# A change to a kernel

A Trainium2 kernel in Tile. Each change is traced through the code before it is run; then its result is given, and at the end why.

## The inputs

The reference program's inputs, by name, type and shape:

~~~text
x: float32 [8, 512, 256]
itok_B_0_7: int32 [8]
condB_tauraws: float32 [8]
cond_256: float32 [8, 64]
condB_bn2: float32 [8]
cond_1024: float32 [8, 256]
L0_cond_weight: float32 [8, 256, 256]
L0_cond_bias: float32 [8, 256]
L0_attn_Wq: float32 [256, 256]
L0_attn_Wk: float32 [256, 256]
L0_attn_Wv: float32 [256, 256]
L0_attn_Wo: float32 [256, 256]
L0_attn_G1: float32 [256, 16]
L0_attn_G2: float32 [16, 256]
L0_attn_gamma: float32 [256]
L0_attn_beta: float32 [256]
L0_attn_theta: float32 [16, 1, 16]
L0_cond2_tau_ctx: float32 []
L0_cond2_Wg: float32 [256, 512]
L0_cond2_bg: float32 [256]
L0_cond2_Wn1: float32 [64, 256]
L0_cond2_bn1: float32 [64]
L0_cond2_Wsoma: float32 [256, 256]
L0_cond2_bsoma: float32 [256]
L0_cond2_Wtemp: float32 [256, 256]
L0_cond2_btemp: float32 [256]
L0_cond2_Wout: float32 [256, 256]
L0_cond2_gamma: float32 [256]
L0_cond2_beta: float32 [256]
L0_ffn_w_gate: float32 [1024, 256]
L0_ffn_w_up: float32 [1024, 256]
L0_ffn_w_down: float32 [256, 1024]
~~~

## The kernel

This version passes the check below. Parts that the changes do not touch are left out, as marked.

~~~python
import heapq
import math
from contextlib import ExitStack
import concourse.bass as bass
import concourse.tile as tile
from concourse import mybir
from concourse.masks import make_identity
from concourse._compat import with_exitstack
F32 = mybir.dt.float32
BF = mybir.dt.bfloat16
I32 = mybir.dt.int32
AF = mybir.ActivationFunctionType
ALU = mybir.AluOpType
AX = mybir.AxisListType
P = 128
EPS = 1e-5
MAGIC = 12582912.0
CH = 32
TWO_PI_1 = 6.28125
TWO_PI_2 = 0.001934051513671875
TWO_PI_3 = 1.2556659146e-06
INV_TWO_PI = 0.15915494309189535
HALF_PI = 1.5707963267948966
PI_BELOW = 3.1415925
class Job:
    def __init__(self, engine, rank, made, cost, late):
        self.engine, self.rank, self.made, self.cost, self.late = engine, rank, made, cost, late
        self.waits, self.then, self.done, self.start = 0, [], False, None
class Plan:
    MATMULS = {"ptr": 0.069, "po": 0.028, "pg": 0.125, "pgt": 0.26, "pm": 0.26}
    TABLES = {AF.Gelu: 1, AF.Silu: 2, AF.Exp: 3, AF.Ln: 4, AF.Sin: 5}
    HOP = 0.09
    def __init__(self):
        self.now = 0.0
        self.count = 0
        self.events = []
        self.rank = (0, 0)
        self.queue = []
        self.ready = {e: [] for e in ("vector", "scalar", "gpsimd", "sync")}
        self.busy = dict.fromkeys(("tensor", "vector", "scalar", "gpsimd", "sync"), False)
        self.order = {e: [] for e in self.busy}
        self.uses = {}
        self.pitch = {}
        self.before = {}
        self.table = 0
        self.port = {"vector": 0.0, "gpsimd": 0.0}
        self.tiling = None
        self.idle_from = self.warm = self.transfers = 0.0
    def span(self, ap):
        (row, rows), *rest = ap.ap
        pitch = self.pitch.get(ap.name, row)
        part, lo = divmod(ap.offset, pitch)
        return part, part + row // pitch * (rows - 1) + 1, lo, lo + sum(abs(step) * (n - 1) for step, n in rest) + 1
    def pending(self, ap, reads=False):
        p, q, lo, hi = self.span(ap)
        uses = self.uses[ap.name] = [u for u in self.uses.get(ap.name, ()) if not u[1].done]
        return [
            job for (a, b, c, d), job, write in uses if (write or reads) and a < q and p < b and c < hi and lo < d
        ]
    def left(self, tile):
        return all(u[1].done for u in self.uses.get(tile.name, ()))
    def follow(self, new, old):
        self.before[new.name] = [u[1] for u in self.uses.get(old.name, ()) if not u[1].done]
    def add(self, engine, op, args, kw, made):
        on_chip = lambda v: isinstance(v, bass.AP) and v.space != bass.MemoryType.DRAM
        outs = [v for v in (args[0] if args else kw["out"], kw.get("accum_out")) if isinstance(v, bass.AP)]
# ... lines 67 to 86 left out
        needs = {j for v in ins for j in self.pending(v)}
# ... lines 88 to 132 left out
        done = end + job.late
# ... lines 134 to 142 left out
        self.now, kind, _, what = heapq.heappop(self.events)
# ... lines 144 to 149 left out
        what.done = True
# ... lines 151 to 180 left out
    def keep(self, tc):
        info = mybir.DependencyInfo(mybir.DependencyClass.NoSync, mybir.DependencyReason.SCHED_ONLY)
        for engine in ("tensor", "vector", "scalar", "gpsimd"):
            for before, after in zip(self.order[engine], self.order[engine][1:]):
                tc.add_manual_dep(after.ins, before.ins.name, info, reason="order of issue")
class Engine:
    def __init__(self, plan, name, engine):
        self.plan, self.name, self.engine = plan, name, engine
    def __getattr__(self, op):
        issue = getattr(self.engine, op)
        def planned(*args, **kw):
            made = issue(*args, **kw)
            if op != "value_load":
                self.plan.add(self.name, op, args, kw, made)
            return made
        return planned
class Pool:
    def __init__(self, plan, pool, bufs):
        self.plan, self.pool, self.bufs, self.last = plan, pool, bufs, {}
    def tile(self, shape, dtype, tag=None, name=None):
        made = self.pool.tile(shape, dtype, tag=tag or name, name=name)
        self.plan.pitch[made.name] = math.prod(shape[1:])
        last = self.last.setdefault(tag or name, [])
        if len(last) == self.bufs:
            old = next((t for t in last if t.space == bass.MemoryType.PSUM and self.plan.left(t)), last[0])
            last.remove(old)
            self.plan.follow(made, old)
        last.append(made)
        return made
    def free(self, tag):
        last = self.last.get(tag, ())
        return self.bufs - len(last) + sum(self.plan.left(t) for t in last)
@with_exitstack
def adaln_attn_ffn_kernel(ctx: ExitStack, tc: tile.TileContext, a: dict, out: bass.AP):
    nc = tc.nc
    x = a["x"]
    B, T, C = x.shape
    NT = T // P
    KC = C // P
    NS = a["weightT"].shape[0]
    H, HD = 16, 16
    NG = 4
    D = a["blend"].shape[0]
    HN = a["wn1T"].shape[1]
    INNER = a["w_gateT"].shape[1]
    KI = INNER // P
    plan = Plan()
    engines = {n: Engine(plan, n, getattr(nc, n)) for n in ("tensor", "vector", "scalar", "gpsimd", "sync")}
    te, ve, ac, gp, sy = engines.values()
    def pool(name, bufs, **kw):
        return Pool(plan, ctx.enter_context(tc.tile_pool(name=name, bufs=bufs, **kw)), bufs)
    cp = pool("const", 1)
    ps = pool("ps", 4, space=bass.MemoryType.PSUM)
    ps_t = pool("ps_t", 1, space=bass.MemoryType.PSUM)
    p1, p2, p3, p4, p6 = (pool(f"p{n}", n) for n in (1, 2, 3, 4, 6))
    def bank(name, dtype=F32):
        return ps.tile([P, 512 if dtype == F32 else 1024], dtype, tag="ps", name=name)
    def four_banks(name):
        return ps_t.tile([P, 4, 512], F32, tag="ptr", name=name)
    def written(*aps):
        return not any(plan.pending(v) for v in aps)
    def needs(*aps, banks=1, four=False, when=lambda: True):
        return lambda: when() and written(*aps) and (ps_t.free("ptr") if four else ps.free("ps") >= banks)
    def paced(*aps):
        return lambda: written(*aps) and not plan.ready["vector"]
    ident = cp.tile([P, P], F32, name="ident")
    make_identity(nc, ident)
    ones = cp.tile([P, P], F32, name="ones")
    ve.memset(ones, 1.0)
    minus_half = cp.tile([P, 1], F32, name="minus_half")
    ve.memset(minus_half, -0.5)
    minus_magic = cp.tile([P, 1], F32, name="minus_magic")
    ve.memset(minus_magic, -MAGIC)
    causal = cp.tile([P, 64], F32, name="causal")
    for r in range(2):
        gp.affine_select(
            out=causal[64 * r : 64 * (r + 1), :],
            in_=ones[64 * r : 64 * (r + 1), :64],
            pattern=[[1, 64]],
# ... lines 260 to 264 left out
    own = cp.tile([P, 2, 2, HD], F32, name="own")
# ... lines 266 to 268 left out
    sid_t = cp.tile([1, B], I32, name="sid_t")
    sy.dma_start(sid_t, a["sid"].rearrange("(o n) -> o n", o=1))
    def load_input(b):
        xs = p4.tile([P, NT, C], F32, tag="x", name=f"x_{b}")
        sy.dma_start(xs, x[b].rearrange("(t p) c -> p t c", p=P))
        sid = sy.value_load(sid_t[0:1, b : b + 1], min_val=0, max_val=NS - 1)
        wt = p1.tile([P, KC, C], F32, tag="wt", name=f"wt_{b}")
        sy.dma_start(
            wt,
            a["weightT"].rearrange("s (k p) o -> s p k o", p=P)[bass.ds(sid, 1)].rearrange("s p k o -> (s p) k o"),
        )
        bt = p2.tile([P, KC], F32, tag="bt", name=f"bt_{b}")
        sy.dma_start(bt, a["biasT"][bass.ds(sid, 1)].rearrange("s p k -> (s p) k"))
        return xs, wt, bt
    first_input = load_input(0)
    def load_w(name, src, eng=None):
        rows, cols = src.shape
        t = cp.tile([P, rows // P, cols], F32, name=name)
        (eng or sy).dma_start(t, src.rearrange("(k p) n -> p k n", p=P))
        return t
    def load_row(name, src):
        t = cp.tile([P, src.shape[0]], F32, name=name)
        sy.dma_start(t, src.partition_broadcast(P))
        return t
    theta_c = cp.tile([P, NG], F32, name="theta_c")
    ac.dma_start(theta_c, a["theta_c"])
    wkv = cp.tile([P, KC, 2, C], F32, name="wkv")
# ... lines 296 to 298 left out
    wo = load_w("wo", a["wo"])
    g1 = cp.tile([P, KC, 32], F32, name="g1")
    ve.memset(g1, 0.0)
    sy.dma_start(g1[:, :, :HD], a["g1"].rearrange("(k p) n -> p k n", p=P))
    g2 = cp.tile([64, C], F32, name="g2")
# ... lines 304 to 306 left out
    gamma_a = load_row("gamma_a", a["gamma_a"])
    beta_a = load_row("beta_a", a["beta_a"])
    w = {}
    tau = p1.tile([P, D + 1], F32, tag="tau", name="tau")
    sy.dma_start(tau, a["taus"].partition_broadcast(P))
    blend = p1.tile([D, C], F32, tag="ends", name="blend")
    sy.dma_start(blend, a["blend"])
    raws = {}
    def load_raw(n, *places):
        rows, cols = a[n].shape
        half = rows // P // 2
        raws[n] = [
            place.tile([P, half * cols], F32, tag=tag, name=f"{n}_raw_{s}") for s, (place, tag) in enumerate(places)
        ]
        for s, raw in enumerate(raws[n]):
            sy.dma_start(
                raw.rearrange("p (k n) -> p k n", k=half), a[n].rearrange("(s k p) n -> s p k n", p=P, s=2)[s]
            )
# ... lines 325 to 328 left out
    w["wn2"] = cp.tile([P, D], F32, name="wn2")
    w["bn1"] = cp.tile([P, 1], F32, name="bn1")
# ... lines 331 to 334 left out
    for n in ("bsoma", "btemp"):
        w[n] = cp.tile([P, KC], F32, name=n)
# ... lines 337 to 341 left out
    for n in ("gamma_c", "beta_c"):
        w[n] = load_row(n, a[n])
    def chunk(t):
        return slice(t * P, (t + 1) * P)
    diag = p1.tile([P, NG, P], F32, tag="tgate", name="diag")
# ... lines 347 to 350 left out
    posn = p1.tile([P, NT], F32, tag="posn", name="posn")
    gp.iota(posn, pattern=[[P, NT]], base=0, channel_multiplier=1, allow_small_or_imprecise_dtypes=True)
    half_pi = cp.tile([P, 1], F32, name="half_pi")
    ve.memset(half_pi, HALF_PI)
    ang = p1.tile([P, NT, H * HD], F32, tag="og", name="ang")
    turns = p1.tile([P, NT, H * HD], F32, tag="x2T", name="turns")
    cs = cp.tile([P, NT, NG * P], F32, name="cs")
    cs_by_head = cs.rearrange("p t (h d e) -> p (t h) d e", e=2, d=HD)
    for tp in range(NT // 2):
# ... lines 360 to 368 left out
        angle, turn = ang[:, two].rearrange("p t m -> p (t m)"), turns[:, two].rearrange("p t m -> p (t m)")
        ve.tensor_scalar(turn, angle, INV_TWO_PI, MAGIC, ALU.mult, ALU.add)
        ve.tensor_scalar(turn, turn, -MAGIC, None, ALU.add)
        for part in (TWO_PI_1, TWO_PI_2, TWO_PI_3):
# ... lines 373 to 375 left out
        heads = slice(2 * tp * H, (2 * tp + 2) * H)
# ... lines 377 to 380 left out
    csT = cp.tile([P, NG, T], F32, name="csT")
    def turned_table():
        for g in range(NG):
            pt = bank(f"pcs_{g}")
            for t in range(NT):
                te.transpose(pt[:, t * P : (t + 1) * P], cs[:, t, g * P : (g + 1) * P], ident)
            ac.copy(csT[:, g, :], pt)
    vz_bufs = []
    for i in range(3):
        vz = cp.tile([P, 2, H // 2, 4, HD], F32, name=f"vz{i}")
        gp.memset(vz, 0.0)
        vz_bufs.append(vz)
    def layer_stats(src, mv_row):
        st = p3.tile([P, nc.vector.BN_STATS_DIM], F32, tag="bn", name="bn")
        ve.bn_stats(st, src)
        ve.bn_aggr(mv_row, st)
    def layer_rstd(mv, name):
        r = p2.tile([P, 2], F32, tag="rstd", name=name)
        gp.tensor_scalar(r, mv[:, :, 1], 4.0 * EPS, None, ALU.add)
        gp.tensor_tensor(r, r, minus_half.to_broadcast([P, 2]), ALU.pow)
        return r
    def attention(b, xs, wt, bt):
        x2s[b] = xs
        xT = p1.tile([P, KC, T], F32, tag="xT", name=f"xT_{b}")
        for k in range(KC):
            pt = bank(f"pxT_{b}_{k}")
            for t in range(NT):
                te.transpose(pt[:, chunk(t)], xs[:, t, chunk(k)], ident)
            ac.copy(xT[:, k, :], pt)
        yield needs(xT, wt, banks=2)
        yT = p1.tile([P, KC, T], F32, tag="yT", name=f"yT_{b}")
        for o in range(KC):
            py = bank(f"py_{b}_{o}")
            for k in range(KC):
                te.matmul(py, wt[:, k, chunk(o)], xT[:, k, :], start=k == 0, stop=k == KC - 1)
            ac.activation(yT[:, o, :], py, AF.Identity, bias=bt[:, o : o + 1])
        wt_free[0] = b + 1
        yield needs(yT, banks=2)
        kTs, qTs, vzs, toks = {}, {}, {}, {}
        def project(t):
            tp, u = divmod(t, 2)
            pkv = bank(f"pkv_{b}_{t}")
            for k in range(KC):
                te.matmul(
                    pkv, yT[:, k, chunk(t)], wkv[:, k].rearrange("p e c -> p (e c)"), start=k == 0, stop=k == KC - 1
                )
            sg = p2.tile([P, H, HD], F32, tag="sg", name=f"sg_{b}_{t}")
            ac.activation(sg.rearrange("p h d -> p (h d)"), pkv[:, :C], AF.Silu)
            if u == 0:
                vzs[tp] = vz_bufs[(b * (NT // 2) + tp) % len(vz_bufs)]
                kTs[tp] = p2.tile([P, NG, 2 * P], F32, tag="kT", name=f"kT_{b}_{tp}")
            ac.copy(vzs[tp][:, u, :, 0:4:3, :], pkv[:, C:].rearrange("p (a e d) -> p a e d", e=2, d=HD))
            toks[t] = tok = p3.tile([P, NG * P], F32, tag="tok", name=f"ktok_{b}_{t}")
            gp.tensor_mul(
                tok.rearrange("p (h d e) -> p h d e", e=2, d=HD),
                sg.unsqueeze(3).to_broadcast([P, H, HD, 2]),
                cs[:, t, :].rearrange("p (h d e) -> p h d e", e=2, d=HD),
            )
        sqT = p1.tile([P, KC, T], F32, tag="xT", name=f"sqT_{b}")
        def queries(o):
            pq = bank(f"pq_{b}_{o}")
            for k in range(KC):
                te.matmul(pq, wq[:, k, chunk(o)], yT[:, k, :], start=k == 0, stop=k == KC - 1)
            ac.activation(sqT[:, o, :], pq, AF.Silu)
        def doubled(tp):
            half = slice(2 * P * tp, 2 * P * (tp + 1))
            qTs[tp] = qT = p2.tile([P, NG, 2 * P], F32, tag="qT", name=f"qT_{b}_{tp}")
            for e in range(2):
                for s in range(2):
                    sy.dma_start(qT[e::2, s::2, :], sqT[64 * s : 64 * (s + 1), :, half])
            gp.tensor_mul(qT, qT, csT[:, :, half])
        total = [None]
        sts = {}
        def turn(t):
            tp, u = divmod(t, 2)
            pt = bank(f"pkT_{b}_{t}")
            for g in range(NG):
                te.transpose(pt[:, chunk(g)], toks[t][:, chunk(g)], ident)
            ac.copy(kTs[tp][:, :, chunk(u)], pt.rearrange("p (g n) -> p g n", n=P))
        def states(t, tok):
            tp, u = divmod(t, 2)
            pst = [bank(f"pst_{b}_{t}_{r}")[:, :P].rearrange("p (g f) -> p g f", g=NG) for r in range(2)]
            for g in range(NG):
                for r, hh in ((0, 0), (1, 1), (0, 1), (1, 0)):
                    rows = slice(64 * r, 64 * (r + 1))
                    cols = slice(P * g + 64 * hh, P * g + 64 * (hh + 1))
                    te.matmul(
                        pst[r][64 * hh : 64 * (hh + 1), g, :],
                        tok[rows, cols],
                        vzs[tp][rows, u, 2 * g + hh, 0:4:3, :],
                        start=True,
                        stop=True,
                    )
            for r in range(2):
                c = 2 * t + r
                if c:
                    sts[c] = p6.tile([P, NG, 2, 2 * HD], F32, tag="st", name=f"st_{b}_{c}")
                    gp.tensor_mul(
                        sts[c],
                        total[0].rearrange("p (g f) -> p g f", g=NG).unsqueeze(2).to_broadcast([P, NG, 2, 2 * HD]),
                        own.rearrange("p h e d -> p h (e d)").unsqueeze(1).to_broadcast([P, NG, 2, 2 * HD]),
                    )
                if c == 2 * NT - 1:
                    break
                new = p3.tile([P, P], F32, tag="total", name=f"total_{b}_{c}")
                src = pst[r].rearrange("p g f -> p (g f)")
                if c:
                    ve.tensor_add(new, src, total[0])
                else:
                    ve.tensor_copy(new, src)
                total[0] = new
        ets, aTs = {}, {}
        def energies(tp, hh):
            kT, qT = kTs[tp], qTs[tp]
            pes = [bank(f"pe_{b}_{tp}_{2 * hh + e}").rearrange("p (g u n) -> p g u n", g=NG, u=2) for e in range(2)]
            for g in range(NG):
                for u in range(2):
                    for e, r in ((0, 0), (1, 1), (0, 1), (1, 0)):
                        rows = slice(32 * (2 * hh + e), 32 * (2 * hh + e + 1))
                        at = slice(P * u + 64 * r, P * u + 64 * (r + 1))
                        te.matmul(
                            pes[e][64 * r : 64 * (r + 1), g, u, :], kT[rows, g, at], qT[rows, g, at], start=True, stop=True
                        )
            for e in range(2):
                et = p4.tile([P, NG, 2, 64], F32, tag="et", name=f"et_{b}_{tp}_{2 * hh + e}")
                ve.tensor_mul(
                    et.rearrange("p g u n -> p (g u) n"),
                    pes[e].rearrange("p g u n -> p (g u) n"),
                    causal.unsqueeze(1).to_broadcast([P, 2 * NG, 64]),
                )
                ets[tp, hh, e] = et
        def output(tp):
            qT, vz = qTs[tp], vzs[tp]
            po = [bank(f"po_{b}_{tp}_{r}")[:, :256].rearrange("p (h u n) -> p h u n", h=2, u=2) for r in range(2)]
            begun = set()
            def out(half, pair, u, r, *factors, last):
                q = 32 * pair
                te.matmul(po[r][q : q + 32, half, u, :], *factors, start=(r, q) not in begun, stop=last)
                begun.add((r, q))
            for u in range(2):
                for r in range(2):
                    c = 4 * tp + 2 * u + r
                    if c:
                        at = slice(P * u + 64 * r, P * u + 64 * (r + 1))
                        for half in range(2):
                            for pair in range(4):
                                g, hh = 2 * half + pair // 2, pair % 2
                                out(half, pair, u, r, sts[c][:, g, hh, :], qT[:, g, at], last=False)
            for half in range(2):
                for u in range(2):
                    for e in range(2):
                        for turn in range(2):
                            for pair in range(4):
                                g, hh, r = 2 * half + pair // 2, pair % 2, (pair + turn) % 2
                                rows = slice(64 * r, 64 * (r + 1))
                                out(
                                    half,
                                    pair,
                                    u,
                                    r,
                                    vz[rows, u, 2 * g + hh, 2 * e : 2 * e + 2, :].rearrange("p e d -> p (e d)"),
                                    ets[tp, hh, e][rows, g, u, :],
                                    last=half == 1 and u == 1 and e == 1,
                                )
            aTs[tp] = p2.tile([P, 2, 2 * P], F32, tag="aT", name=f"aT_{b}_{tp}")
            for r in range(2):
                ac.copy(aTs[tp].rearrange("p h (u r n) -> p h u r n", u=2, r=2)[:, :, :, r, :], po[r])
        def turned(t):
            yield needs(toks[t])
            turn(t)
            yield needs(toks[t], vzs[t // 2], banks=2)
            states(t, toks[t])
        project(0)
        yield needs(yT)
        queries(0)
        yield needs(yT)
        queries(1)
        if b == 0:
            yield needs(cs, banks=4)
            turned_table()
        doubled(0)
        yield needs(yT)
        project(1)
        yield from turned(0)
        yield needs(yT)
        project(2)
        yield needs(when=lambda: tail[b - 1])
        doubled(1)
        yield from turned(1)
        yield needs(kTs[0], qTs[0], banks=2)
        energies(0, 0)
        yield needs(yT)
        project(3)
        yield from turned(2)
        yield needs(kTs[0], qTs[0], banks=2)
        energies(0, 1)
        yield needs(ets[0, 1, 0], ets[0, 1, 1], sts[3], banks=2, when=lambda: done[b - 1, "attention"])
        output(0)
        gp.tensor_add(xs, xs, beta_a.unsqueeze(1).to_broadcast([P, NT, C]))
        yield from turned(3)
        yield needs(yT)
        pg = bank(f"pg_{b}")[:64, : T // 2]
        for tp in range(NT // 2):
            for k in range(KC):
                for u in range(2):
                    te.matmul(
                        pg[32 * u : 32 * (u + 1), chunk(tp)],
                        g1[:, k, :],
                        yT[:, k, chunk(2 * tp + u)],
                        start=k == 0,
                        stop=k == KC - 1,
                    )
        g1T = p1.tile([64, T // 2], F32, tag="g1T", name=f"g1T_{b}")
        ac.copy(g1T, pg)
        head[b] = True
        yield needs(kTs[1], qTs[1], banks=2)
        energies(1, 0)
        yield needs(g1T, banks=2)
        pgts = [bank(f"pgt_{b}_{r}").rearrange("p (u c) -> p u c", u=2) for r in range(2)]
        for tp in range(NT // 2):
            for u in range(2):
                rows = slice(32 * u, 32 * (u + 1))
                te.matmul(pgts[u][:, tp, :], g1T[rows, chunk(tp)], g2[rows, :], start=True, stop=True)
        gates = []
        for r in range(2):
            gate = p2.tile([P, 2, C], F32, tag="gate", name=f"gate_{b}_{r}")
            ac.activation(gate, pgts[r], AF.Tanh, scale=0.5)
            gates.append(gate)
        yield needs(kTs[1], qTs[1], banks=2)
        energies(1, 1)
        og = p1.tile([P, NT, C], F32, tag="og", name=f"og_{b}")
        for tp in range(NT // 2):
            t = 2 * tp
            if tp == 1:
                yield needs(ets[1, 1, 0], ets[1, 1, 1], sts[7], banks=2)
                output(1)
                tail[b] = True
            yield needs(aTs[tp])
            pw = bank(f"pw_{b}_{t}").rearrange("p (t c) -> p t c", t=2)
            for u in range(2):
                for k in range(KC):
                    te.matmul(
                        pw[:, u, :], aTs[tp][:, k, chunk(u)], wo[:, k, :], start=k == 0, stop=k == KC - 1
                    )
            mv = p2.tile([P, 2, 2], F32, tag="mv", name=f"mv_{b}_{t}")
            for u in range(2):
                ve.scalar_tensor_tensor(
                    og[:, t + u, :], gates[u][:, tp, :], 1.0, pw[:, u, :], ALU.add, ALU.mult
                )
                layer_stats(og[:, t + u, :], mv[:, u, :])
            rstd = layer_rstd(mv, f"rstd_a{b}_{t}")
            for u in range(2):
                ve.scalar_tensor_tensor(
                    og[:, t + u, :], og[:, t + u, :], mv[:, u, 0:1], gamma_a, ALU.subtract, ALU.mult
                )
                ve.scalar_tensor_tensor(
                    xs[:, t + u, :], og[:, t + u, :], rstd[:, u : u + 1], xs[:, t + u, :], ALU.mult, ALU.add
                )
            normed[b] = tp + 1
    def setup_cond2():
        ids = p1.tile([P, 1], I32, tag="ids", name="ids")
        gp.iota(ids, pattern=[[0, 1]], base=0, channel_multiplier=1)
        def of_ids(mask, scale, offset, name):
            part = p1.tile([P, 1], I32, tag="part", name=f"part_{name}")
            ve.tensor_scalar(part, ids, mask, None, ALU.bitwise_and)
            v = p1.tile([P, 1], F32, tag=name, name=name)
            ve.tensor_scalar(v, part, scale, offset, ALU.mult, ALU.add)
            return v
        place = of_ids(CH - 1, 1.0, 0.0, "place")
        left = of_ids(CH - 1, -1.0, float(CH - 1), "left")
        lag = p1.tile([P, CH], F32, tag="lag", name="lag")
        gp.iota(lag, pattern=[[1, CH]], base=0, channel_multiplier=0, allow_small_or_imprecise_dtypes=True)
        ve.tensor_scalar(lag, lag, place, None, ALU.subtract)
        within = p1.tile([P, CH], F32, tag="within", name="within")
        ve.tensor_scalar(within, lag, 0.0, None, ALU.is_ge)
# ... lines 656 to 662 left out
        own_trace = p1.tile([P, D], F32, tag="own_trace", name="own_trace")
        gp.iota(own_trace, pattern=[[1, D]], base=0, channel_multiplier=0, allow_small_or_imprecise_dtypes=True)
        ve.tensor_scalar(own_trace, own_trace, trace, None, ALU.is_equal)
        posn = p1.tile([P, T], F32, tag="tgate", name="posn")
# ... lines 667 to 674 left out
        behind = p1.tile([P, T], F32, tag="cq", name="behind")
# ... lines 676 to 678 left out
        w["tail"] = cp.tile([P, 4, D], F32, name="tail")
# ... lines 680 to 683 left out
        w["bw_c"] = cp.tile([P, KC, D], F32, name="bw_c")
        bw = w["bw_c"]
        red = p1.tile([P, KC], F32, tag="red", name="red")
# ... lines 687 to 689 left out
        nsp = cp.tile([P, D + 1], F32, name="nsp")
# ... lines 691 to 696 left out
        nsp_r = p1.tile([P, 1], F32, tag="nsp_r", name="nsp_r")
        ve.tensor_reduce(nsp_r, own_trace, AX.X, ALU.add)
        tails = p1.tile([P, D], F32, tag="tails", name="tails")
# ... lines 700 to 702 left out
        w["alpha"] = cp.tile([P, 1], F32, name="alpha")
        ac.activation(w["alpha"], nsp[:, D : D + 1], AF.Exp)
        ac.activation(tails, tails, AF.Exp)
        w["reach"] = cp.tile([P, T], F32, name="reach")
        ac.activation(w["reach"], posn, AF.Exp, scale=nsp_r)
        w["decay"] = cp.tile([P, D, CH], F32, name="decay")
# ... lines 709 to 712 left out
            gp.tensor_copy(w["tail"][rows, r, :], tails[rows, :])
# ... lines 714 to 719 left out
        many = p1.tile([P, KC, P // D, D], F32, tag="ends", name="many")
        ve.tensor_copy(many, bw.unsqueeze(2).to_broadcast([P, KC, P // D, D]))
        w["bw_r"] = cp.tile([P, C], F32, name="bw_r")
# ... lines 723 to 728 left out
        means = p1.tile([P, KC], F32, tag="means", name="means")
# ... lines 730 to 733 left out
    def setup_ffn():
        w["wstep"] = cp.tile([P, 3], F32, name="wstep")
        for i, n in enumerate(("w_gateT", "w_upT", "w_downT")):
# ... lines 737 to 739 left out
            sums = p2.tile([P, 2], F32, tag="sums", name=f"sums_{i}")
# ... lines 741 to 748 left out
            inv = p2.tile([P, 1], F32, tag="winv", name=f"winv_{i}")
            ve.reciprocal(inv, mean)
            q = cp.tile([P, rows // P, cols], BF, name=n)
# ... lines 752 to 759 left out
    def cond2(b, part, parts):
        n = NT // parts
        tiles = range(part * n, (part + 1) * n)
        x2 = x2s[b]
        if part == 0:
            own2[b] = dict(
                xT=p1.tile([P, KC * T], F32, tag="x2T", name=f"x2T_{b}"),
                cT=p1.tile([P, KC * T], F32, tag="cT", name=f"cT_{b}"),
            )
        o2 = own2[b]
        def mine(name):
            return o2[name][:, part * KC * n * P : (part + 1) * KC * n * P].rearrange("p (k n) -> p k n", k=KC)
        def made(name, pool, shape, dtype=F32, tag=None):
            if part == 0:
                o2[name] = pool.tile(shape, dtype, tag=tag or name, name=f"{name}_{b}")
            return o2[name]
        def at(t):
            return chunk(t - tiles[0])
        xT, cT = mine("xT"), mine("cT")
        for k in range(KC):
            pt = bank(f"px2T_{b}_{part}_{k}")[:, : n * P]
            for t in tiles:
                te.transpose(pt[:, at(t)], x2[:, t, chunk(k)], ident)
            ac.copy(xT[:, k, :], pt)
            before = o2["cT"][:, (k + 1) * n * P - 1 : (k + 1) * n * P] if part else 0.0
            ve.tensor_tensor_scan(
                cT[:, k, :], w["alpha"].to_broadcast([P, n * P]), xT[:, k, :], before, ALU.mult, ALU.add
            )
        scanned[b] = part + 1
        yield needs(xT)
        ph = bank(f"ph_{b}_{part}")[:, : n * P // 2]
        for k in range(KC):
            for s in range(2):
                te.matmul(
                    ph[HN * s : HN * (s + 1), :],
                    w["wn1T"][:, k, :],
                    xT[:, k, s * (n * P // 2) : (s + 1) * (n * P // 2)],
                    start=k == 0,
                    stop=k == KC - 1,
                )
        h1 = p1.tile([P, T // 2], F32, tag="h1", name=f"h1_{b}_{part}")[:, : n * P // 2]
        ac.activation(h1, ph, AF.Gelu, bias=w["bn1"])
        yield needs(xT)
        made("soma", p2, [P, KC * T])
        soma = mine("soma")
        for o in range(KC):
            pso = bank(f"pso_{b}_{part}_{o}")[:, : n * P]
            for k in range(KC):
                te.matmul(pso, w["wsomaT"][:, k, chunk(o)], xT[:, k, :], start=k == 0, stop=k == KC - 1)
            ac.activation(soma[:, o, :], pso, AF.Gelu, bias=w["bsoma"][:, o : o + 1])
            yield needs(xT) if o + 1 < KC else needs(h1, banks=2, when=lambda: blended[b - 1])
        mod = made("mod", p2, [P, NT, D])[:, tiles[0] : tiles[0] + n]
        pms = [
            bank(f"pm_{b}_{part}_{s}")[:, : n // 2 * D].rearrange("p (t d) -> p t d", d=D) for s in range(2)
        ]
        for t in range(n // 2):
            for s in range(2):
                rows = slice(HN * s, HN * (s + 1))
                te.matmul(pms[s][:, t, :], h1[rows, chunk(t)], w["wn2"][rows, :], start=True, stop=True)
        for s in range(2):
            ve.tensor_add(
                mod[:, s * (n // 2) : (s + 1) * (n // 2), :],
                pms[s],
                w["bn2"].unsqueeze(1).to_broadcast([P, n // 2, D]),
            )
        ac.activation(mod, mod, AF.Tanh, scale=0.5)
        ve.tensor_scalar(mod, mod, 0.5, 1.0, ALU.mult, ALU.add)
        modt = made("modt", p1, [P, NT, 4, D])[:, tiles[0] : tiles[0] + n]
        gp.tensor_mul(
            modt, mod.unsqueeze(2).to_broadcast([P, n, 4, D]), w["tail"].unsqueeze(1).to_broadcast([P, n, 4, D])
        )
        dms = []
        for d in range(0, D, 4):
            dm = made(f"dm{d}", p2, [P, NT, 4, CH], tag="dm")[:, tiles[0] : tiles[0] + n]
            gp.tensor_mul(
                dm,
                w["decay"][:, d : d + 4].unsqueeze(1).to_broadcast([P, n, 4, CH]),
                mod[:, :, d : d + 4].unsqueeze(3).to_broadcast([P, n, 4, CH]),
            )
            dms.append(dm)
# ... lines 840 to 869 left out
        rows = slice(32 * tiles[0], 32 * (tiles[-1] + 1))
        ve.tensor_mul(ends[rows, :], pc[rows, :], w["bw_r"][rows, :])
        yield needs(ends, banks=2, when=lambda: ended[b] == part and done[b - 1, "cond2"])
        made("tempT", p1, [P, KC * T], tag="c2")
        tempT = mine("tempT")
        rows = slice(0, 32 * (tiles[-1] + 1))
# ... lines 876 to 885 left out
        ended[b] = part + 1
# ... lines 887 to 911 left out
        for o in range(KC):
# ... lines 913 to 922 left out
            gate = p1.tile([P, T], F32, tag="tgate", name=f"tgate_{b}_{part}_{o}")[:, : n * P]
            ac.activation(gate, pgt, AF.Tanh, bias=w["btemp"][:, o : o + 1], scale=0.5)
            ve.scalar_tensor_tensor(soma[:, o, :], gate, 1.0, soma[:, o, :], ALU.add, ALU.mult)
        yield needs(soma, when=lambda: begun[b - 1, "ffn"])
# ... lines 927 to 932 left out
        for t in tiles[::2]:
# ... lines 934 to 937 left out
            squares = p2.tile([P, 2], F32, tag="squares", name=f"squares_{b}_{t}")
# ... lines 939 to 945 left out
            rstd = p2.tile([P, 2], F32, tag="rstd_c", name=f"rstd_{b}_{t}")
# ... lines 947 to 968 left out
    def act_scales(amax, shape, name):
        ve.tensor_scalar(amax, amax, 1e-5, 1.0 / 127.0, ALU.max, ALU.mult)
        inv = p2.tile(shape, F32, tag="inv" + name[0], name=name)
        ve.reciprocal(inv, amax)
        return inv
    def ffn(b):
# ... lines 975 to 977 left out
        def inner(t):
            h = p2.tile([P, INNER], F32, tag="h", name=f"h_{b}_{t}")
# ... lines 980 to 993 left out
            hmax = p2.tile([P, 1], F32, tag="hmax", name=f"hmax_{b}_{t}")
            ve.tensor_reduce(hmax, h, AX.X, ALU.max, apply_absolute_value=True)
            hinv = act_scales(hmax, [P, 1], f"h_inv_{b}_{t}")
            hstep = p2.tile([P, 1], F32, tag="hstep", name=f"hstep_{b}_{t}")
            ve.tensor_scalar(hstep, hmax, w["wstep"][:, 2:3], None, ALU.mult)
            ve.tensor_scalar(h, h, hinv, MAGIC, ALU.mult, ALU.add)
            hq = p2.tile([P, INNER], BF, tag="hq", name=f"hq_{b}_{t}")
            ac.activation(hq, h, AF.Identity, bias=minus_magic)
            hqT = p2.tile([P, KI, P], BF, tag="hqT", name=f"hqT_{b}_{t}")
# ... lines 1003 to 1005 left out
        for t in range(NT):
# ... lines 1007 to 1009 left out
            yield needs(hqT)
            pd = bank(f"pd_{b}_{t}")[:, :C]
            for k in range(KI):
                te.matmul(pd, hqT[:, k, :], w["w_downT"][:, k, :], start=k == 0, stop=k == KI - 1)
            res = p2.tile([P, C], F32, tag="res", name=f"res_{b}_{t}")
            ve.scalar_tensor_tensor(res, pd, hstep, x2[:, t, :], ALU.mult, ALU.add)
            sy.dma_start(out[b, chunk(t), :], res)
    x2s, cqs, own2 = {}, {}, {}
    passed, blended, normed = {-1: True}, {-1: True}, dict.fromkeys(range(B), 0)
    for b in range(B):
        passed[b] = blended[b] = False
    scanned, ended, quantized = dict.fromkeys(range(B), 0), dict.fromkeys(range(B), 0), dict.fromkeys(range(B), 0)
    loaded = {0: first_input}
    wt_free = [0]
    head, tail, begun, done = {}, {}, {}, {}
    for b in range(-1, B):
        head[b] = tail[b] = b < 0
        for what in ("attention", "cond2", "ffn"):
            begun[b, what] = done[b, what] = b < 0
    done[0, "setup_cond2"] = done[0, "setup_ffn"] = False
    running = {}
    following = {"load": 1, "attention": 0, "cond2": 0, "ffn": 0}
    def start(rank, b, what, parts, ready):
        running[rank] = [ready, b, what, parts]
    def first(b, part, parts):
        x2 = x2s[b][:, part * NT // parts : (part + 1) * NT // parts]
        return needs(x2, banks=2, when=lambda: scanned[b] == part and normed[b] * parts > 2 * part)
    start((4, 0), 0, "setup_cond2", setup_cond2(), paced(blend, tau))
    start((4, 1), 0, "setup_ffn", setup_ffn(), paced())
    while True:
        b = following["load"]
        if b < B and wt_free[0] >= b and (b < 3 or done[max(b - 4, 0), "ffn"]):
            plan.rank = (3, b)
            loaded[b] = load_input(b)
            following["load"] += 1
        b = following["attention"]
        if b < B and b in loaded and head[b - 1]:
            start((3, b), b, "attention", attention(b, *loaded[b]), needs(loaded[b][0], banks=2))
            following["attention"] += 1
        b = following["cond2"]
        if b < B and normed[b] >= (2 if b + 1 < B else 1) and passed[b - 1] and done[0, "setup_cond2"] and done[0, "setup_ffn"]:
            parts = 1 if b + 1 < B else 2
            for part in range(parts):
                start((2, b, part), b, ("cond2", part), cond2(b, part, parts), first(b, part, parts))
            following["cond2"] += 1
        b = following["ffn"]
        if b < B and quantized[b] and done[b - 1, "ffn"]:
            start((1, b), b, "ffn", ffn(b), lambda: True)
            following["ffn"] += 1
        ripe = [] if plan.queue else [r for r in sorted(running) if running[r][0]()]
        if ripe:
            plan.rank = ripe[0]
            _, b, what, parts = running[ripe[0]]
            ready = next(parts, None)
            if ready is None:
                done[b, what] = True
                if what == ("cond2", 1 if b + 1 == B else 0):
                    done[b, "cond2"] = True
                del running[ripe[0]]
            else:
                running[ripe[0]][0] = ready
        elif plan.events:
# ... lines 1072 to 1076 left out
def kernel(**inputs):
# ... lines 1078 to 1081 left out
    L = "L0_"
# ... lines 1083 to 1120 left out
    for name, v in laid.items():
        v = np.ascontiguousarray(v)
        arrays[f"in_{name}_dram"] = v
        aps[name] = nc.dram_tensor(f"in_{name}_dram", v.shape, mybir.dt.from_np(v.dtype), kind="ExternalInput").ap()
    shape = i["x"].shape
    out = nc.dram_tensor("out_0_dram", shape, F32, kind="ExternalOutput").ap()
# ... lines 1127 to 1131 left out
~~~

## The check

Each version is built for the chip and then run in the instruction-level simulator with its race detector on. The run must end, and the outputs must be finite and agree with the reference within bounds. A version can fail by a data race, a semaphore race, a deadlock, NaN or inf, wrong values, a read of memory that it has not written, or a refusal by the build. The simulator fills memory that was never written with NaN and refuses most reads of bytes that still belong to an earlier tile. Tile gives a tile its slot at its first write; tiles of one tag take their slots in the order in which the code first writes them, while other ready work may be reordered; a deadlock over slots is found when the kernel is built. The race detector takes semaphore waits and drains, with what follows from them, as order. Queue order serves between TensorE's matmuls and transposes, except in the row-tile case below; on another engine it does not order a compute instruction's write after an earlier compute instruction's read, whatever the distance. It also counts as data races, when nothing orders them, two engines on one PSUM bank and 32-partition quadrant, reads included; two matmuls from different row tiles of one tiling mode into one bank and quadrant; and two Pool instructions in which different Q7 cores both read or both write the same 16 partitions, the cores being counted from each operand's start partition. A wait on an engine's compute instruction covers its earlier compute instructions. Most reads of SBUF or PSUM bytes last written under another tensor's name are refused, padding included.

## Change 1, to the kernel above

~~~diff
--- before.py
+++ after.py
@@ -27,7 +27,7 @@
         self.engine, self.rank, self.made, self.cost, self.late = engine, rank, made, cost, late
         self.waits, self.then, self.done, self.start = 0, [], False, None
 class Plan:
-    MATMULS = {"ptr": 0.069, "po": 0.028, "pg": 0.125, "pgt": 0.26, "pm": 0.26}
+    MATMULS = {"ptr": 0.069, "pe": 0.0248, "po": 0.028, "pg": 0.125, "pgt": 0.26, "pm": 0.26}
     TABLES = {AF.Gelu: 1, AF.Silu: 2, AF.Exp: 3, AF.Ln: 4, AF.Sin: 5}
     HOP = 0.09
     def __init__(self):
@@ -232,7 +232,7 @@
     cp = pool("const", 1)
     ps = pool("ps", 4, space=bass.MemoryType.PSUM)
     ps_t = pool("ps_t", 1, space=bass.MemoryType.PSUM)
-    p1, p2, p3, p4, p6 = (pool(f"p{n}", n) for n in (1, 2, 3, 4, 6))
+    p1, p2, p3, p4, p7 = (pool(f"p{n}", n) for n in (1, 2, 3, 4, 7))
     def bank(name, dtype=F32):
         return ps.tile([P, 512 if dtype == F32 else 1024], dtype, tag="ps", name=name)
     def four_banks(name):
@@ -428,7 +428,6 @@
             ac.activation(sg.rearrange("p h d -> p (h d)"), pkv[:, :C], AF.Silu)
             if u == 0:
                 vzs[tp] = vz_bufs[(b * (NT // 2) + tp) % len(vz_bufs)]
-                kTs[tp] = p2.tile([P, NG, 2 * P], F32, tag="kT", name=f"kT_{b}_{tp}")
             ac.copy(vzs[tp][:, u, :, 0:4:3, :], pkv[:, C:].rearrange("p (a e d) -> p a e d", e=2, d=HD))
             toks[t] = tok = p3.tile([P, NG * P], F32, tag="tok", name=f"ktok_{b}_{t}")
             gp.tensor_mul(
@@ -456,6 +455,8 @@
             pt = bank(f"pkT_{b}_{t}")
             for g in range(NG):
                 te.transpose(pt[:, chunk(g)], toks[t][:, chunk(g)], ident)
+            if u == 0:
+                kTs[tp] = p2.tile([P, NG, 2 * P], F32, tag="kT", name=f"kT_{b}_{tp}")
             ac.copy(kTs[tp][:, :, chunk(u)], pt.rearrange("p (g n) -> p g n", n=P))
         def states(t, tok):
             tp, u = divmod(t, 2)
@@ -474,7 +475,7 @@
             for r in range(2):
                 c = 2 * t + r
                 if c:
-                    sts[c] = p6.tile([P, NG, 2, 2 * HD], F32, tag="st", name=f"st_{b}_{c}")
+                    sts[c] = p7.tile([P, NG, 2, 2 * HD], F32, tag="st", name=f"st_{b}_{c}")
                     gp.tensor_mul(
                         sts[c],
                         total[0].rearrange("p (g f) -> p g f", g=NG).unsqueeze(2).to_broadcast([P, NG, 2, 2 * HD]),
@@ -490,25 +491,27 @@
                     ve.tensor_copy(new, src)
                 total[0] = new
         ets, aTs = {}, {}
-        def energies(tp, hh):
+        def energies(tp):
             kT, qT = kTs[tp], qTs[tp]
-            pes = [bank(f"pe_{b}_{tp}_{2 * hh + e}").rearrange("p (g u n) -> p g u n", g=NG, u=2) for e in range(2)]
+            pes = four_banks(f"pe_{b}_{tp}").rearrange("p j (g u n) -> p j g u n", g=NG, u=2)
             for g in range(NG):
                 for u in range(2):
-                    for e, r in ((0, 0), (1, 1), (0, 1), (1, 0)):
-                        rows = slice(32 * (2 * hh + e), 32 * (2 * hh + e + 1))
-                        at = slice(P * u + 64 * r, P * u + 64 * (r + 1))
-                        te.matmul(
-                            pes[e][64 * r : 64 * (r + 1), g, u, :], kT[rows, g, at], qT[rows, g, at], start=True, stop=True
-                        )
-            for e in range(2):
-                et = p4.tile([P, NG, 2, 64], F32, tag="et", name=f"et_{b}_{tp}_{2 * hh + e}")
+                    for turn in range(2):
+                        for j in range(4):
+                            r = (j + turn) % 2
+                            rows = slice(32 * j, 32 * (j + 1))
+                            at = slice(P * u + 64 * r, P * u + 64 * (r + 1))
+                            te.matmul(
+                                pes[64 * r : 64 * (r + 1), j, g, u, :], kT[rows, g, at], qT[rows, g, at], start=True, stop=True
+                            )
+            for hh in range(2):
+                et = p2.tile([P, 2, NG, 2, 64], F32, tag="et", name=f"et_{b}_{tp}_{hh}")
                 ve.tensor_mul(
-                    et.rearrange("p g u n -> p (g u) n"),
-                    pes[e].rearrange("p g u n -> p (g u) n"),
-                    causal.unsqueeze(1).to_broadcast([P, 2 * NG, 64]),
+                    et.rearrange("p e g u n -> p (e g u) n"),
+                    pes[:, 2 * hh : 2 * hh + 2].rearrange("p e g u n -> p (e g u) n"),
+                    causal.unsqueeze(1).to_broadcast([P, 4 * NG, 64]),
                 )
-                ets[tp, hh, e] = et
+                ets[tp, hh] = et
         def output(tp):
             qT, vz = qTs[tp], vzs[tp]
             po = [bank(f"po_{b}_{tp}_{r}")[:, :256].rearrange("p (h u n) -> p h u n", h=2, u=2) for r in range(2)]
@@ -539,7 +542,7 @@
                                     u,
                                     r,
                                     vz[rows, u, 2 * g + hh, 2 * e : 2 * e + 2, :].rearrange("p e d -> p (e d)"),
-                                    ets[tp, hh, e][rows, g, u, :],
+                                    ets[tp, hh][rows, e, g, u, :],
                                     last=half == 1 and u == 1 and e == 1,
                                 )
             aTs[tp] = p2.tile([P, 2, 2 * P], F32, tag="aT", name=f"aT_{b}_{tp}")
@@ -550,6 +553,46 @@
             turn(t)
             yield needs(toks[t], vzs[t // 2], banks=2)
             states(t, toks[t])
+        gates = []
+        ready = {"energies": 0, "gates": False}
+        def heads():
+            for tp in range(NT // 2):
+                yield needs(
+                    kTs.get(tp, xs),
+                    qTs.get(tp, xs),
+                    four=True,
+                    when=lambda: ready["energies"] > tp and written(kTs[tp], qTs[tp]) and done[b - 1, "heads"],
+                )
+                energies(tp)
+                yield needs(ets[tp, 0], ets[tp, 1], sts[4 * tp + 3], banks=2)
+                output(tp)
+                outputs[b] = tp + 1
+                if tp == 0:
+                    gp.tensor_add(xs, xs, beta_a.unsqueeze(1).to_broadcast([P, NT, C]))
+                    og = p1.tile([P, NT, C], F32, tag="og", name=f"og_{b}")
+                yield needs(aTs[tp], when=lambda: ready["gates"])
+                t = 2 * tp
+                pw = bank(f"pw_{b}_{t}").rearrange("p (t c) -> p t c", t=2)
+                for u in range(2):
+                    for k in range(KC):
+                        te.matmul(
+                            pw[:, u, :], aTs[tp][:, k, chunk(u)], wo[:, k, :], start=k == 0, stop=k == KC - 1
+                        )
+                mv = p2.tile([P, 2, 2], F32, tag="mv", name=f"mv_{b}_{t}")
+                for u in range(2):
+                    ve.scalar_tensor_tensor(
+                        og[:, t + u, :], gates[u][:, tp, :], 1.0, pw[:, u, :], ALU.add, ALU.mult
+                    )
+                    layer_stats(og[:, t + u, :], mv[:, u, :])
+                rstd = layer_rstd(mv, f"rstd_a{b}_{t}")
+                for u in range(2):
+                    ve.scalar_tensor_tensor(
+                        og[:, t + u, :], og[:, t + u, :], mv[:, u, 0:1], gamma_a, ALU.subtract, ALU.mult
+                    )
+                    ve.scalar_tensor_tensor(
+                        xs[:, t + u, :], og[:, t + u, :], rstd[:, u : u + 1], xs[:, t + u, :], ALU.mult, ALU.add
+                    )
+                normed[b] = tp + 1
         project(0)
         yield needs(yT)
         queries(0)
@@ -558,26 +601,22 @@
         if b == 0:
             yield needs(cs, banks=4)
             turned_table()
+        yield needs(when=lambda: outputs[b - 1] == 2) if 0 else needs(yT)
         doubled(0)
-        yield needs(yT)
         project(1)
         yield from turned(0)
         yield needs(yT)
         project(2)
-        yield needs(when=lambda: tail[b - 1])
-        doubled(1)
         yield from turned(1)
-        yield needs(kTs[0], qTs[0], banks=2)
-        energies(0, 0)
+        ready["energies"] = 1
+        start((1.5, b, 1), b, "heads", heads(), lambda: True)
         yield needs(yT)
         project(3)
+        yield needs(when=lambda: outputs[b - 1] == 2)
+        doubled(1)
         yield from turned(2)
-        yield needs(kTs[0], qTs[0], banks=2)
-        energies(0, 1)
-        yield needs(ets[0, 1, 0], ets[0, 1, 1], sts[3], banks=2, when=lambda: done[b - 1, "attention"])
-        output(0)
-        gp.tensor_add(xs, xs, beta_a.unsqueeze(1).to_broadcast([P, NT, C]))
         yield from turned(3)
+        ready["energies"] = 2
         yield needs(yT)
         pg = bank(f"pg_{b}")[:64, : T // 2]
         for tp in range(NT // 2):
@@ -593,50 +632,17 @@
         g1T = p1.tile([64, T // 2], F32, tag="g1T", name=f"g1T_{b}")
         ac.copy(g1T, pg)
         head[b] = True
-        yield needs(kTs[1], qTs[1], banks=2)
-        energies(1, 0)
-        yield needs(g1T, banks=2)
+        yield needs(g1T, banks=2, when=lambda: done[b - 1, "heads"])
         pgts = [bank(f"pgt_{b}_{r}").rearrange("p (u c) -> p u c", u=2) for r in range(2)]
         for tp in range(NT // 2):
             for u in range(2):
                 rows = slice(32 * u, 32 * (u + 1))
                 te.matmul(pgts[u][:, tp, :], g1T[rows, chunk(tp)], g2[rows, :], start=True, stop=True)
-        gates = []
         for r in range(2):
             gate = p2.tile([P, 2, C], F32, tag="gate", name=f"gate_{b}_{r}")
             ac.activation(gate, pgts[r], AF.Tanh, scale=0.5)
             gates.append(gate)
-        yield needs(kTs[1], qTs[1], banks=2)
-        energies(1, 1)
-        og = p1.tile([P, NT, C], F32, tag="og", name=f"og_{b}")
-        for tp in range(NT // 2):
-            t = 2 * tp
-            if tp == 1:
-                yield needs(ets[1, 1, 0], ets[1, 1, 1], sts[7], banks=2)
-                output(1)
-                tail[b] = True
-            yield needs(aTs[tp])
-            pw = bank(f"pw_{b}_{t}").rearrange("p (t c) -> p t c", t=2)
-            for u in range(2):
-                for k in range(KC):
-                    te.matmul(
-                        pw[:, u, :], aTs[tp][:, k, chunk(u)], wo[:, k, :], start=k == 0, stop=k == KC - 1
-                    )
-            mv = p2.tile([P, 2, 2], F32, tag="mv", name=f"mv_{b}_{t}")
-            for u in range(2):
-                ve.scalar_tensor_tensor(
-                    og[:, t + u, :], gates[u][:, tp, :], 1.0, pw[:, u, :], ALU.add, ALU.mult
-                )
-                layer_stats(og[:, t + u, :], mv[:, u, :])
-            rstd = layer_rstd(mv, f"rstd_a{b}_{t}")
-            for u in range(2):
-                ve.scalar_tensor_tensor(
-                    og[:, t + u, :], og[:, t + u, :], mv[:, u, 0:1], gamma_a, ALU.subtract, ALU.mult
-                )
-                ve.scalar_tensor_tensor(
-                    xs[:, t + u, :], og[:, t + u, :], rstd[:, u : u + 1], xs[:, t + u, :], ALU.mult, ALU.add
-                )
-            normed[b] = tp + 1
+        ready["gates"] = True
     def setup_cond2():
         ids = p1.tile([P, 1], I32, tag="ids", name="ids")
         gp.iota(ids, pattern=[[0, 1]], base=0, channel_multiplier=1)
@@ -786,7 +792,7 @@
                 cT[:, k, :], w["alpha"].to_broadcast([P, n * P]), xT[:, k, :], before, ALU.mult, ALU.add
             )
         scanned[b] = part + 1
-        yield needs(xT)
+        yield needs(xT, when=lambda: modulated[b] == part)
         ph = bank(f"ph_{b}_{part}")[:, : n * P // 2]
         for k in range(KC):
             for s in range(2):
@@ -816,6 +822,7 @@
             for s in range(2):
                 rows = slice(HN * s, HN * (s + 1))
                 te.matmul(pms[s][:, t, :], h1[rows, chunk(t)], w["wn2"][rows, :], start=True, stop=True)
+        modulated[b] = part + 1
         for s in range(2):
             ve.tensor_add(
                 mod[:, s * (n // 2) : (s + 1) * (n // 2), :],
@@ -1011,20 +1018,20 @@
             pd = bank(f"pd_{b}_{t}")[:, :C]
             for k in range(KI):
                 te.matmul(pd, hqT[:, k, :], w["w_downT"][:, k, :], start=k == 0, stop=k == KI - 1)
-            res = p2.tile([P, C], F32, tag="res", name=f"res_{b}_{t}")
+            res = p1.tile([P, C], F32, tag="res", name=f"res_{b}_{t}")
             ve.scalar_tensor_tensor(res, pd, hstep, x2[:, t, :], ALU.mult, ALU.add)
             sy.dma_start(out[b, chunk(t), :], res)
     x2s, cqs, own2 = {}, {}, {}
     passed, blended, normed = {-1: True}, {-1: True}, dict.fromkeys(range(B), 0)
     for b in range(B):
         passed[b] = blended[b] = False
-    scanned, ended, quantized = dict.fromkeys(range(B), 0), dict.fromkeys(range(B), 0), dict.fromkeys(range(B), 0)
+    scanned, modulated, ended, quantized = (dict.fromkeys(range(B), 0) for _ in range(4))
     loaded = {0: first_input}
     wt_free = [0]
-    head, tail, begun, done = {}, {}, {}, {}
+    head, outputs, begun, done = {}, {}, {}, {}
     for b in range(-1, B):
-        head[b] = tail[b] = b < 0
-        for what in ("attention", "cond2", "ffn"):
+        head[b], outputs[b] = b < 0, 2 * (b < 0)
+        for what in ("attention", "heads", "cond2", "ffn"):
             begun[b, what] = done[b, what] = b < 0
     done[0, "setup_cond2"] = done[0, "setup_ffn"] = False
     running = {}
@@ -1043,7 +1050,7 @@
             loaded[b] = load_input(b)
             following["load"] += 1
         b = following["attention"]
-        if b < B and b in loaded and head[b - 1]:
+        if b < B and b in loaded and head[b - 1] and outputs[b - 1]:
             start((3, b), b, "attention", attention(b, *loaded[b]), needs(loaded[b][0], banks=2))
             following["attention"] += 1
         b = following["cond2"]
~~~

### Trace

1. Hunks in order.
- `MATMULS` gains `"pe"`: a cost figure.
- `p6` becomes `p7`.
- The `kT` tile() call leaves `project`.
- It lands in `turn`, under `u == 0`.
- Tag `st` gets 7 slots.
- `energies(tp)` writes one `four_banks` tile (tag `ptr`); `et` becomes 2 slots of `[P,2,4,2,64]`.
- `output` reads `ets[tp, hh][rows, e, g, u, :]`.
- New generator `heads`: energies, output, the `xs` add, `og`, `pw`, norm.
- Attention is reordered; `doubled(1)` sits behind `outputs[b - 1] == 2`; `heads` starts at rank `(1.5, b, 1)`.
- The gates wait on `done[b - 1, "heads"]`; the old tail is removed.
- `cond2` waits on `modulated[b] == part`, set after the `pms` matmuls.
- `res` drops to one slot.
- New flags; attention b also needs `outputs[b - 1]`.

2. Sizes: `sts[7]` and `2 * NT - 1` give NT = 4, T = 512; C = 256; NG = 4.

3. Do two row tiles write one bank? `rows = slice(32 * j, 32 * (j + 1))` and the output is `pes[64 * r : 64 * (r + 1), j, g, u, :]`, so bank j receives row tile j only. For g=0, u=0, turn=0: (j,r) = (0,0),(1,1),(2,0),(3,1); turn=1: (0,1),(1,0),(2,1),(3,0). For g=3, u=1 the columns are 448..511 of each bank. The Trainium skill, "PSUM — Partial Sum Buffer", forbids different row tiles on one bank at once; the index `j` on both sides keeps them apart.

4. Is all of `pes` written, and do the start flags hurt? Per bank 4·2·64 = 512 columns, both partition halves, 64 matmuls over four banks: full cover. Each has `start=True, stop=True`, so cleared written-bits drop no partial sum.

5. The evacuation. `pes[:, 2 * hh : 2 * hh + 2]` spans two banks; strides e 512, g 128, u 64 merge into `(e g u)` = 16 = `4 * NG`, matching the `causal` broadcast. The Trainium skill, "Advanced Engine Details and Errata", states that trn2 can read several PSUM banks in one instruction. There is one PSUM input, on VectorE, the tile's only reader. Each read depends on the matmuls into its own two banks; any matmul still running targets another bank.

6. Head mapping. Old bank `2 * hh + e` held rows `32 * (2 * hh + e)`. New j = 2·hh + e: hh=1, e=0 is bank 2, rows 64..95, as before. `ets[tp, hh][rows, e, g, u, :]` names the same 64×64 block.

7. Tag `ptr`, one slot. `energies` allocates, writes and reads inside one generator step, behind `four=True`, so it holds nothing across a yield. The other users of `four_banks` are in lines left out. PSUM stays at 4 + 4 banks.

8. SBUF per partition: `et` 4×2048 becomes 2×4096 bytes; `st` gains 4·2·32·4 = 1024; `res` loses 256·4 = 1024. Net zero.

9. `vz_bufs[(2b + tp) % 3]` is rotated by hand. Batch 0 uses 0,1; batch 1 uses 2,0; batch 2 uses 1,2. Can a buffer be overwritten before its reader is traced? `project(2)` of batch 1 writes buffer 0, read by `output(0)` of batch 0; attention 1 starts only when `outputs[0]` is nonzero, set after that call. `project(0)` of batch 2 writes buffer 1, read by `output(1)` of batch 0; `outputs[1] >= 1` needs `energies(0)` of batch 1, gated by `done[0, "heads"]`. Both readers precede the writes in the code, so Tile has the write-after-read edge.

10. Slot reuse, tag by tag, asking whether the previous owner's readers are already traced.
- `qT` (2): `qT_b_0` follows `qT_{b-1}_0`, last read in `output(0)`, before the start. `qT_b_1` follows `qT_{b-1}_1`; `outputs[b - 1] == 2` stands directly before `doubled(1)`.
- `kT` (2): `turn(0)` follows `kT_{b-1}_0`; `turn(2)` comes after the same `== 2` wait.
- `st` (7): c = 1..7 fill all slots. Batch b's c = 1,2,3 replace 1,2,3 of b−1, read in `output(0)`; c = 4..7 come after the `== 2` wait. With six slots c = 7 would need c = 1's; seven removes that.
- `tok` (3): `project(3)` replaces tok 0 after `turned(0)`.
- `et` (2): `energies(1)` follows `output(0)`; the next batch follows `done[b - 1, "heads"]`.
- `gate` (2), `og` (1), `aT` (2): all read inside `heads`, all reallocated behind `done[b - 1, "heads"]`.
- `g1T` (1): the write of b+1 follows `outputs[b] == 2`, which follows `ready["gates"]` of b, set after the `pgts` matmuls.
- `xT`/`sqT`, `yT` (1): `doubled(1)`, `project(3)` and `pg` precede `head[b] = True`.
No tag asks for a slot whose reader comes later.

11. Is there a cycle among the flags? `heads(b)` needs `ready["energies"]`, `ready["gates"]` and `done[b - 1, "heads"]`. Attention b needs flags of b−1 and, through `b in loaded`, `wt_free[0]` and, from b = 3 on, `done[max(b - 4, 0), "ffn"]` of an earlier batch. For b = 0: `outputs[-1] = 2`, `done[-1, "heads"] = True`. The main loop sets `done[b, what]` with what = `"heads"` when the generator ends. The chain descends in b and terminates.

12. Names at each yield. `heads` is started after `doubled(0)` and `turned(1)`, so `kTs[0]`, `qTs[0]`, `sts[3]` exist. It reaches tp = 1 only after `ready["gates"]`, so `kTs[1]`, `qTs[1]`, `sts[7]` exist. `if 0` selects `needs(yT)`. The tuples `(1.5, b, 1)`, `(1, b)`, `(2, b, part)` sort. Whether the omitted lines name `p6` or `tail` cannot be seen; no printed line does.

13. `xs`. The Pool add of `beta_a` runs once, at tp = 0, after the transposes that read `xs` and before the VectorE update; `cond2` still waits on `normed[b]`, set after each pair's update. The removed `done[b - 1, "attention"]` and `tail[b - 1]` waits are replaced by those of step 10.

14. `modulated`. Part 0 sees 0 == 0 and proceeds; part 1 of the last batch waits for 1, set once part 0's `pms` matmuls, the readers of the single `h1` slot, are traced. Part 0 waits on `blended[b - 1]` only, so part 1 is released.

15. `res` in one slot: t = 0 is written by VectorE and read by `sy.dma_start(out[b, chunk(t), :], res)` in the same step; t = 1's write waits for that store's release. This serializes and loses nothing.

16. Weighing. No certain fault appears in the printed lines. The riskiest new access is four row tiles writing one PSUM tile, closed by `pes[..., j, g, u, :]` paired with `rows = slice(32 * j, ...)`; next is cross-batch slot reuse, closed by `outputs[b - 1] == 2` and `done[b - 1, "heads"]`. What remains is a possible slot deadlock at build time, from the changed interleaving with the omitted parts of `cond2` and `ffn` that share `ptr` and single-slot tags. The version is expected to pass.

Verdict before the run: it passes the check (chance of passing: 69 in 100).

### Result

The version passed the check. It also gave the right result on a Trainium2 chip.

## Why change 1 passed

A near version deadlocked:

~~~text
DeadlockException: Deadlock detected!
Tile h1_7_1_7683 (needed by I-7684, InstActivation from kernel.py::192) is waiting for a slot of tag 'h1' of pool 'p1' (bufs=1); all of that tag's slots are held by h1_7_0_7587.
If the tiles on a line above must be live at the same time, raise bufs= for their tag or give some of them another tag.
  line 1133, in kernel: with tile.TileContext(nc) as tc:
~~~

From that version to this one:

~~~diff
--- before.py
+++ after.py
@@ -793,5 +793,5 @@
             )
         scanned[b] = part + 1
-        yield needs(xT)
+        yield needs(xT, when=lambda: modulated[b] == part)
         ph = bank(f"ph_{b}_{part}")[:, : n * P // 2]
         for k in range(KC):
@@ -823,4 +823,5 @@
                 rows = slice(HN * s, HN * (s + 1))
                 te.matmul(pms[s][:, t, :], h1[rows, chunk(t)], w["wn2"][rows, :], start=True, stop=True)
+        modulated[b] = part + 1
         for s in range(2):
             ve.tensor_add(
@@ -1025,5 +1026,5 @@
     for b in range(B):
         passed[b] = blended[b] = False
-    scanned, ended, quantized = dict.fromkeys(range(B), 0), dict.fromkeys(range(B), 0), dict.fromkeys(range(B), 0)
+    scanned, modulated, ended, quantized = (dict.fromkeys(range(B), 0) for _ in range(4))
     loaded = {0: first_input}
     wt_free = [0]
~~~

The weakest place is tag `h1`, one slot in `p1`, in the last batch (b = 7), where `parts` is 2 and two `cond2` generators run interleaved. Each part writes its own tile with `ac.activation(h1, ph, AF.Gelu, ...)`, then yields; the readers, the `pms` matmuls, come only after `needs(h1, banks=2, when=lambda: blended[b - 1])`. The rule comes from the message: with `bufs=1`, `h1_7_1_7683` gets no slot while `h1_7_0_7587` is live.

In the near version, `yield needs(xT)` let part 1 trace its Gelu write (I-7684) before part 0's readers. `keep` chains the planned instructions of TensorE, VectorE, ScalarE and GpSimd, each engine's in order of issue, so likely part 0's ScalarE or TensorE work stood behind that blocked write, and the release of `h1_7_0` behind that work; the message names only the two tiles. The build found the cycle, so no program existed.

Here `when=lambda: modulated[b] == part` holds part 1 until `modulated[b] = part + 1`, which follows part 0's `pms` matmuls. The passing kernel also had the bare `yield needs(xT)`; no printed line guarded `h1` there, so likely only the plan's timing kept the order, and the reordered attention shifted it (not run separately). The chip run also gave the right result.

The trace in hindsight. Step 14 decided it: it tied `modulated` to the readers of the single `h1` slot. Step 16 left it out of the ranking and named the PSUM tile as riskiest.

Step 10 holds on `st`: with six slots c = 7 would follow c = 1 of the same batch, which `output(0)` reads, and no flag holds `turned(3)` behind that call; with seven it follows c = 7 of the previous batch, behind `outputs[b - 1] == 2`.

Steps 7, 12 and 16 rested on left-out lines; the result settles `ptr`, `p6` and `tail`.

To carry over. When a change reorders interleaved generators whose issue order is pinned per engine, check every single-slot tag written before a yield and read after it, in unchanged code too: where the next writer is in another generator, let a flag hold it until the earlier tile's readers are traced, or raise `bufs=` for the tag or give one of the tiles another tag.
